# A change to a kernel

A Trainium2 kernel in raw Bass. Each change is traced through the code before it is run; then its result is given, and at the end why.

## The inputs

The reference program's inputs, by name, type and shape:

~~~text
L0_attn_a_hidden_states: float32 [2, 2048, 256]
L0_attn_a_Wq: float32 [256, 256]
L0_attn_a_Wk: float32 [256, 256]
L0_attn_a_Wv: float32 [256, 256]
L0_attn_a_Wc: float32 [256, 256]
L0_attn_a_terrace_mix: float32 [64]
L0_attn_a_index_decays: float32 [16, 64]
L0_attn_a_mega_decays: float32 [16]
L0_attn_b_w_gate: float32 [256, 4]
L0_attn_b_w_q: float32 [256, 128]
L0_attn_b_w_k: float32 [4, 256, 128]
L0_attn_b_w_v: float32 [4, 256, 256]
L0_attn_b_w_gk1: float32 [4, 256, 16]
L0_attn_b_w_gk2: float32 [4, 16, 128]
L0_attn_b_b_gk: float32 [4, 128]
L0_attn_b_w_ks: float32 [256, 128]
L0_attn_b_w_vs: float32 [256, 256]
L0_attn_b_w_gk1s: float32 [256, 16]
L0_attn_b_w_gk2s: float32 [16, 128]
L0_attn_b_b_gks: float32 [128]
L0_attn_b_w_g: float32 [256, 256]
L0_attn_b_w_o: float32 [256, 256]
L0_attn_b_norm_w: float32 [64]
L0_ffn_gate_w: float32 [16, 256]
L0_ffn_w_gate: float32 [16, 256, 128]
L0_ffn_w_up: float32 [16, 256, 128]
L0_ffn_w_down: float32 [16, 128, 256]
L0_ffn_ws_gate: float32 [256, 128]
L0_ffn_ws_up: float32 [256, 128]
L0_ffn_ws_down: float32 [128, 256]
~~~

## The kernel

This version passes the check below. Parts that the changes do not touch are left out, as marked.

~~~python
import numpy as np
import concourse.bass as bass
from concourse import mybir
from contextlib import ExitStack
F32 = mybir.dt.float32
BF16 = mybir.dt.bfloat16
U32 = mybir.dt.uint32
ALU = mybir.AluOpType
ACT = mybir.ActivationFunctionType
AX = mybir.AxisListType
ds = bass.ds
P = 128
B, L, D = 2, 2048, 256
T = B * L
KC = D // P
NT = L // P
LN_EPS = 1e-5
H, DH, SEG = 16, 16, 64
# ... lines 19 to 33 left out
    def sb(self, name, shape, dt=F32):
        return self.ctx.enter_context(self.nc.sbuf_tensor(self.tag + name, shape, dt))
    def ps(self, name, shape, dt=F32):
        return self.ctx.enter_context(self.nc.psum_tensor(self.tag + name, shape, dt))
    def sem(self, name):
        self.sems.append(self.nc.alloc_semaphore(self.tag + name))
        return self.sems[-1]
# ... lines 41 to 53 left out
def phase_project(nc, x, wq, wk, wv, q_parts, k_parts, q_full, k_tok, v_tok, terrace_mix, index_decays, mega_decays,
                  tw, eid, decay, stream, sq, sk, kh, vh, vs,
                  ident, identb, mask):
    with ExitStack() as ctx:
        m = Mem(nc, ctx, "pj_")
        G = 4
        W = G * P
# ... lines 61 to 74 left out
        part = m.sb("part", [P, 2, 4, 3, W], BF16)
        rest = m.sb("rest", [P, 2, 4, W])
        kk, vv = m.sb("kk", [P, B, H, NT * DH]), m.sb("vv", [P, B, H, NT * EV])
# ... lines 78 to 97 left out
        def _(sp):
# ... lines 99 to 111 left out
            sp.dma_start(lam_raw[:, :], mega_decays.to_broadcast([R, H])).then_inc(cin, 16)
            for n in range(NS):
# ... lines 114 to 123 left out
                if n == NSB + 2:
# ... lines 125 to 131 left out
                    sp.dma_start(vs[0:SEG, 0, EV:NT * EV], v_tok[0, SEG:P, 0:(NT - 1) * EV]).then_inc(head_in, 16)
                    sp.dma_start(vs[SEG:P, 0, :], v_tok[0, 0:SEG, :]).then_inc(head_in, 16)
                for i, j in enumerate(ORDER):
# ... lines 135 to 142 left out
                    sp.dma_start(dst[:, b * D + half:b * D + half + P, st * W:(st + 1) * W].rearrange("s p t -> p s t"),
                                 part[:, u, j, :, :]).then_inc(stored[b][u], 16)
# ... lines 145 to 162 left out
        def _(pool):
# ... lines 164 to 178 left out
            for z in range(2):
                ins = pool.tensor_copy(mask[:, z, :].rearrange("p (s c) -> p s c", s=2),
                                       mask32[:, :].unsqueeze(1).to_broadcast([P, 2, TW]))
# ... lines 182 to 187 left out
            for n in range(NS):
                u = n % 2
                for j in range(2):
                    pool.wait_ge(s_c0, 4 * n + j + 3)
                    pool.tensor_tensor(rest[:, u, j, :], full[:, u, j, :], part[:, u, j, 0, :], ALU.subtract).then_inc(g_r, 1)
                for j in range(2):
                    pool.wait_ge(s_c1, 4 * n + j + 3)
                    pool.tensor_tensor(part[:, u, j, 2, :], rest[:, u, j, :], part[:, u, j, 1, :], ALU.subtract).then_inc(g_p2, 1)
# ... lines 196 to 200 left out
        def _(dve):
# ... lines 202 to 211 left out
            def scale_of(n):
                dve.wait_ge(s_std, n + 1)
                nc.vector.reciprocal(rstd[:, n, :], std[:, n, :]).then_inc(s_rstd, 1)
# ... lines 215 to 221 left out
            for n in range(NS):
# ... lines 223 to 225 left out
                for i, j in ((0, 2), (1, 3)):
                    dve.wait_ge(s_full, 4 * n + i + 1)
                    nc.vector.tensor_copy(part[:, u, j, 0, :], full[:, u, j, :]).then_inc(s_c0, 1)
                for i, j in ((0, 2), (1, 3)):
                    dve.wait_ge(s_c0, 4 * n + i + 1)
                    nc.vector.tensor_tensor(rest[:, u, j, :], full[:, u, j, :], part[:, u, j, 0, :], ALU.subtract
                                            ).then_inc(s_r, 1)
                for i, j in ((0, 2), (1, 3)):
                    dve.wait_ge(s_r, 2 * n + i + 1)
                    nc.vector.tensor_copy(part[:, u, j, 1, :], rest[:, u, j, :]).then_inc(s_c1, 1)
                for i, j in ((2, 0), (3, 1)):
                    dve.wait_ge(s_full, 4 * n + i + 1)
                    nc.vector.tensor_copy(part[:, u, j, 0, :], full[:, u, j, :]).then_inc(s_c0, 1)
                for i, j in ((0, 2), (1, 3)):
                    dve.wait_ge(s_c1, 4 * n + i + 1)
                    nc.vector.tensor_tensor(part[:, u, j, 2, :], rest[:, u, j, :], part[:, u, j, 1, :], ALU.subtract
# ... lines 242 to 244 left out
                for i, j in ((2, 0), (3, 1)):
                    dve.wait_ge(g_r, 2 * n + j + 1)
                    nc.vector.tensor_copy(part[:, u, j, 1, :], rest[:, u, j, :]).then_inc(s_c1, 1)
# ... lines 248 to 255 left out
        def _(act):
# ... lines 257 to 260 left out
            def normalise(n):
                act.wait_ge(s_nb, n + 1)
                if n:
                    act.wait_ge(s_T, n * KC)
                for t in range(G):
                    ins = nc.scalar.activation(hn[:, t, :], x_s[:, n, t, :], ACT.Identity, bias=nbias[:, n, t:t + 1],
                                               scale=rstd[:, n, t:t + 1])
                ins.then_inc(s_hn, 1)
# ... lines 269 to 295 left out
            normalise(0)
            deviation(1)
            keep_turned(0)
            for n in range(NS):
                keep_full(n, 0)
                keep_full(n, 1)
                if n + 1 < NS:
                    normalise(n + 1)
# ... lines 304 to 373 left out
NQ = 4
KK = 3
QUADS = [(i, 7 - i, 8 + i, NT - 1 - i) for i in range(NQ)]
MISSING = 3.0e38
def phase_attend(nc, q_parts, k_parts, k_tok, v_tok, tw, eid, decay, sq, sk, kh, vh, vs, ident, identb, mask, Y, kv_dram, x, q_full, wc, kvc,
                 q0, x0, wc_s, own, state, keep):
    with ExitStack() as ctx:
# ... lines 381 to 383 left out
        NHEAD = B * H
        NG = NHEAD * NQ
# ... lines 386 to 396 left out
            return alone + paired
        units = [blocks(q) for q in range(NQ)]
        first = [sum(1 + len(u) for u in units[:q]) for q in range(NQ + 1)]
        UH = first[NQ]
        def unit(g, k):
            return g // NQ * UH + first[g % NQ] + k
        def unit_end(g):
            return unit(g, 0) + 1 + len(units[g % NQ])
        e_at = [P * t * (t - 1) // 2 for t in range(NT)]
        kvo = m.sb("kvo", [P, NT, KVW])
        E = m.sb("E", [P, P * NT * (NT - 1) // 2 + 4 * P])
        Tt = m.sb("Tt", [P, NQ, NQ, TW])
        TTs = m.sb("TTs", [P, 2, NQ * P])
        mn, rs = m.sb("mn", [P, NQ, NQ, KK]), m.sb("rs", [P, NQ, NQ, KK])
# ... lines 411 to 417 stand in the diff
        pcs_s, pcsT = m.sb("pcs_s", [P, CW]), m.sb("pcsT", [P, CW])
        kvr, kvn = m.sb("kvr", [P, KVW]), m.sb("kvn", [R, 2, DH * DH])
        den, rden = m.sb("den", [R, 1]), m.sb("rden", [R, 1])
        S = [m.ps(f"S{j}", [P, CH]) for j in range(NS_B)]
        pcs = m.ps("pcs", [P, CW])
        M = m.ps("M", [P, CW])
        s_ready = m.sem("ready")
        qk_in = [m.sem(f"qk_in{u}") for u in range(2)]
        kv_in = [m.sem(f"kv_in{u}") for u in range(2)]
        QK_LOADS, KV_LOADS = 16 * 2 * SLOTS, 16 * 4
        s_S, s_mn, s_E = m.sem("S_written"), m.sem("minima"), m.sem("E_done")
# ... lines 429 to 435 stand in the diff
        s_own, kvc_in, s_keep = m.sem("own"), m.sem("kvc_in"), m.sem("keep")
        s_den, s_kvn, ahead = m.sem("den"), m.sem("kvn"), m.sem("ahead")
        kv_out = [m.sem(f"kv_out{u}") for u in range(2)]
        block = ctx.enter_context(nc.Block())
        @block.sync
        def _(sp):
            def load_qk(n):
                u, slot = n % 2, 0
                for lo, hi in Q_PARTS:
                    for part in range(lo, hi):
                        sp.dma_start(sq[slot * DH:(slot + 1) * DH, u, :],
                                     q_parts[part, n * DH:(n + 1) * DH, :]).then_inc(qk_in[u], 16)
                        slot += 1
                slot = 0
                for part, reps in enumerate(K_REPS):
                    for _ in range(reps):
                        sp.dma_start(sk[slot * DH:(slot + 1) * DH, u, :],
                                     k_parts[part, n * DH:(n + 1) * DH, :]).then_inc(qk_in[u], 16)
                        slot += 1
            def load_kv(n):
# ... lines 456 to 458 left out
                sp.dma_start(vs[0:SEG, u, EV:NT * EV], v_tok[n, SEG:P, 0:(NT - 1) * EV]).then_inc(kv_in[u], 16)
# ... lines 460 to 462 left out
            for n in range(NHEAD):
                if n + 2 < NHEAD:
# ... lines 465 to 467 left out
                    sp.wait_ge(s_kvo, n + 1)
# ... lines 469 to 479 left out
                    sp.dma_start(wc_s[:, :, :], wc).then_inc(ahead, 16)
            sp.wait_ge(ahead, 48)
            for u in range(2):
                sp.wait_ge(kv_out[u], 16 * (NHEAD // 2))
        @block.gpsimd
        def _(pool):
            pool.memset(mn[:, :, :, :], MISSING)
            pool.memset(rs[:, :, :, :], 0.0)
            pool.memset(kvo[:, :, DH * DH:KVW], 1.0).then_inc(s_ready, 1)
            pool.memset(c2[:, :, :, :, :], 0.0).then_inc(s_ready, 1)
            pool.memset(vs[0:SEG, :, 0:EV], 0.0).then_inc(s_ready, 1)
            pool.wait_ge(s_ready, 3)
            def differences(g):
                pool.wait_ge(s_top, g + 1)
                pool.tensor_tensor(diff[:, g % 2, :, :], mn[:, g % NQ, :, :],
                                   top[:, g % 2, :].unsqueeze(2).to_broadcast([P, NQ, KK]), ALU.subtract
                                   ).then_inc(s_diff, 1)
            def weights(g):
                q = g % NQ
# ... lines 499 to 512 stand in the diff
                pool.tensor_tensor(c2[:, g % 2, :, :, PAD:PAD + 2],
                                   fi[:, :, :].unsqueeze(3).to_broadcast([P, NQ, KK, 2]),
                                   eid[:, h, :].unsqueeze(1).unsqueeze(1).to_broadcast([P, NQ, KK, 2]),
                                   ALU.mult).then_inc(s_c2, 1)
            def diag_sums(g):
                pool.wait_ge(s_E, unit(g, 0) + 1)
                w = P // 2
                pool.tensor_tensor(half[:, :, 0:w], Tt[:, g % NQ, :, SEG:SEG + w], Tt[:, g % NQ, :, SEG + w:TW], ALU.add
                                   ).then_inc(s_half, 1)
                step = 6 * g + 1
                while w > 2:
                    w //= 2
                    pool.wait_ge(s_half, step)
                    pool.tensor_tensor(half[:, :, 0:w], half[:, :, 0:w], half[:, :, w:2 * w], ALU.add).then_inc(s_half, 1)
                    step += 1
                pool.wait_ge(s_half, step)
                pool.tensor_tensor(rs[:, g % NQ, :, 0], half[:, :, 0], half[:, :, 1], ALU.add).then_inc(s_ds, 1)
            def products(n, t0, t1):
                u = n % 2
                if t0 == 0:
                    if n:
                        pool.wait_ge(kv_in[u], (n // 2 + u) * KV_LOADS)
                    if n:
                        pool.wait_ge(s_KV, n)
                k3 = kh[:, u, :].rearrange("p (t d) -> p t d", t=NT)
                v3 = vh[:, u, :].rearrange("p (t e) -> p t e", t=NT)
                for t in range(t0, t1):
                    ins = pool.tensor_tensor(kvo[:, t, 0:DH * DH].rearrange("p (d e) -> p d e", d=DH),
                                             k3[:, t, :].unsqueeze(2).to_broadcast([P, DH, DH]),
                                             v3[:, t, 0:DH].unsqueeze(1).to_broadcast([P, DH, DH]), ALU.mult)
                if t1 == NT:
                    ins.then_inc(s_kvo, 1)
            differences(0)
            diag_sums(0)
            for g in range(NG):
                n, q = divmod(g, NQ)
                weights(g)
                if q == 3:
                    products(n, 0, 5)
                elif n and q == 0:
                    products(n - 1, 5, 10)
                elif n and q == 1:
                    products(n - 1, 10, NT)
                if g + 1 < NG:
                    differences(g + 1)
                    diag_sums(g + 1)
            products(NHEAD - 1, 5, NT)
            pool.memset(own[:, :, :], 1.0).then_inc(s_own, 1)
            pool.wait_ge(s_own, 1)
            pool.affine_select(out=own[:, :, :], in_=own[:, :, :], compare_op=ALU.is_ge, fill=0.0, base=0,
                               pattern=[[-DH, HH], [0, DH]], channel_multiplier=1).then_inc(s_own, 1)
            pool.wait_ge(s_own, 2)
            pool.affine_select(out=own[:, :, :], in_=own[:, :, :], compare_op=ALU.is_ge, fill=0.0, base=DH - 1,
                               pattern=[[DH, HH], [0, DH]], channel_multiplier=-1).then_inc(s_own, 1)
            pool.wait_ge(s_own, 3)
            pool.wait_ge(kvc_in, 16)
            SS = state.shape[3]
            for n in range(2):
                for j in range(KC):
                    pool.tensor_tensor(out=state[:, n, j, :, :, :],
                                       in0=kvc[:, j, n * SS:(n + 1) * SS, :].unsqueeze(2).to_broadcast([P, SS, HH, DH]),
                                       in1=own[:, :, :].unsqueeze(1).to_broadcast([P, SS, HH, DH]), op=ALU.mult
                                       ).then_inc(s_own, 1)
            pool.wait_ge(s_own, 3 + 2 * KC)
        @block.scalar
        def _(act):
# ... lines 579 to 600 left out
            def factors(g):
                act.wait_ge(s_diff, g + 1)
                nc.scalar.activation(f[:, g % NQ, :, :], diff[:, g % 2, :, :], ACT.Exp, scale=-1.0).then_inc(s_f, 1)
# ... lines 604 to 608 left out
            def keep_pcsT(n):
                act.wait_ge(s_pT, n + 1)
                if n:
                    act.wait_ge(s_KV, n)
                nc.scalar.copy(pcsT[:, :], M[:, :]).then_inc(s_pTs, 1)
            def keep_kvr(n):
                act.wait_ge(s_KV, n + 1)
                if n:
                    act.wait_ge(s_K2, n)
                nc.scalar.copy(kvr[:, :], M[:, 0:KVW]).then_inc(s_kvr, 1)
            window_exps(0)
            for k in range(1, 1 + len(units[0])):
                exps(0, k)
            for g in range(NG):
# ... lines 623 to 640 stand in the diff
            keep_kvr(NHEAD - 1)
        @block.vector
        def _(dve):
            nc.vector.tensor_scalar(keep[:, :], tw[:, :], 1.0 / SCALE, -1.0 / SCALE, ALU.mult, ALU.add).then_inc(s_keep, 1)
            dve.wait_ge(s_ready, 1)
            def window_minima(g):
                v = unit(g, 0)
                dve.wait_ge(s_S, v + 1)
                nc.vector.tensor_reduce(
                    mn[:, g % NQ, :, 0].rearrange("p (b s) -> p b s", b=2),
                    S[v % NS_B][:, :].rearrange("p (b c) -> p b c", b=2)[:, :, 0:2 * TW].rearrange(
                        "p b (s c) -> p b s c", s=2), AX.X, ALU.min).then_inc(s_mn, 1)
            def minima(g, k):
                q = g % NQ
                v = unit(g, k)
                at = [s * KK + 1 + j for s, j, c0, w in units[q][k - 1]]
                w = units[q][k - 1][0][3]
                dve.wait_ge(s_S, v + 1)
                if len(at) == 1:
                    nc.vector.tensor_reduce(mn[:, q, :, :].rearrange("p s k -> p (s k)")[:, at[0]:at[0] + 1],
                                            S[v % NS_B][:, 0:w], AX.X, ALU.min).then_inc(s_mn, 1)
                else:
                    nc.vector.tensor_reduce(mn[:, q, :, :].rearrange("p s k -> p (s k)")[:, at[0]:at[1] + 1:at[1] - at[0]],
                                            S[v % NS_B][:, :].rearrange("p (i c) -> p i c", i=2)[:, :, 0:w], AX.X, ALU.min
                                            ).then_inc(s_mn, 1)
            def tops(g):
# ... lines 667 to 675 stand in the diff
                    dve.wait_ge(s_O, g - 1)
                nc.vector.tensor_copy(TTs[:, g % 2, :], M[:, :]).then_inc(s_TTs, 1)
            def outputs(g):
                n, q = divmod(g, NQ)
                b, h = divmod(n, H)
                o = M[:, 0:NQ * EV].rearrange("p (s e) -> p s e", s=NQ)
                dve.wait_ge(s_O, g + 1)
                nc.vector.reciprocal(inv_t[:, g % 2, :], o[:, :, DH]).then_inc(s_invt, 1)
                dve.wait_ge(s_invt, g + 1)
                for c in range(2):
                    ins = nc.vector.scalar_tensor_tensor(
                        Y[:, b * NT + c * 8 + q:b * NT + c * 8 + 8 - q:7 - 2 * q, h * DH:(h + 1) * DH], o[:, 2 * c:2 * c + 2, 0:DH], tw[:, 0:1],
                        inv_t[:, g % 2, 2 * c:2 * c + 2].unsqueeze(2).to_broadcast([P, 2, DH]), ALU.mult, ALU.mult)
                ins.then_inc(s_Y, 1)
            def normalise(n):
                u = n % 2
                dve.wait_ge(s_K2, n + 1)
                nc.vector.tensor_scalar(den[:, :], M[0:R, DH * DH:KVW], NOISE_EPS, None, ALU.add).then_inc(s_den, 1)
                dve.wait_ge(s_den, 2 * n + 1)
                nc.vector.reciprocal(rden[:, :], den[:, :]).then_inc(s_den, 1)
                dve.wait_ge(s_den, 2 * n + 2)
                if n >= 2:
                    dve.wait_ge(kv_out[u], n // 2 * 16)
                nc.vector.tensor_scalar(kvn[:, u, :], M[0:R, 0:DH * DH], rden[:, 0:1], None, ALU.mult).then_inc(s_kvn, 1)
            window_minima(0)
            for k in range(1, 1 + len(units[0])):
                minima(0, k)
            tops(0)
# ... lines 704 to 710 stand in the diff
                        normalise(n - 1)
                    break
# ... lines 713 to 726 stand in the diff
        def _(pe):
            def window(g):
                n, q = divmod(g, NQ)
                u, v = n % 2, unit(g, 0)
                if q == 0 and n:
                    pe.wait_ge(qk_in[u], (n // 2 + u) * QK_LOADS)
                if v >= NS_B:
                    pe.wait_ge(s_E, v - NS_B + 1)
                for b in range(2):
                    for x in STRIPS:
                        nc.tensor.matmul(S[v % NS_B][x, b * CW:b * CW + 2 * TW], identb[:, x],
                                         mask[:, 1 if q == 0 and b == 0 else 0, :], start=True, stop=True)
                    for s in range(2 * b, 2 * b + 2):
                        t = QUADS[q][s]
# ... lines 741 to 762 left out
            def turned(g):
                q = g % NQ
                pe.wait_ge(s_E, unit(g, 0) + 1)
                if g:
                    pe.wait_ge(s_Y, g)
                if g >= NQ and q == 2:
                    pe.wait_ge(s_pTs, g // NQ)
# ... lines 770 to 800 left out
            def sums(g, s, parts):
                n, q = divmod(g, NQ)
                t = QUADS[q][s]
                if s == 0:
                    pe.wait_ge(s_c2, g + 1)
                    if q == 0 and n:
                        pe.wait_ge(s_pc, n)
                ins = None
                if 0 in parts:
                    ins = add_to(t % 4, (t // 4 * P, t // 4 * P + P), c2[:, g % 2, s, 0, PAD - 2 * t:PAD - 2 * t + R],
                                 Tt[:, q, s, SEG:TW].unsqueeze(1), n)
                for j, (c0, w) in enumerate(chunks(t)):
                    if j not in parts:
                        continue
                    for x in range(min(4, w // P)):
                        nb = (w // P - x + 3) // 4
                        at = e_at[t] + c0 + x * P
                        ins = add_to(x, (2 * j * P, (2 * j + nb) * P),
                                     c2[:, g % 2, s, 1 + j, PAD - 2 * t:PAD - 2 * t + R],
                                     E[:, at:at + nb * 4 * P].rearrange("p (b c) -> p b c", c=4 * P)[:, :, 0:P], n)
                if s == NQ - 1 and 1 in parts:
                    ins.then_inc(s_P, 1)
            def turn_pcs(n):
                pe.wait_ge(s_pc, n + 1)
                pe.wait_ge(s_Y, min(n * NQ + NQ + 2, NG))
                if n == NHEAD - 1:
                    pe.wait_ge(s_kvn, n)
                for j in range(4):
                    for x in STRIPS:
# ... lines 830 to 847 stand in the diff
                nc.tensor.matmul(M[0:R, 0:KVW], decay[:, n % H, :], kvr[:, :], start=True, stop=True).then_inc(s_K2, 1)
# ... lines 849 to 857 stand in the diff
            for g in range(NG):
# ... lines 859 to 889 stand in the diff
        m = Mem(nc, ctx, "mg_")
        G = 2
        W = G * P
        NS = T // W
        SS = W // SEG
        LW = 2 * W
        ident = m.sb("ident", [P, P])
        kvc1 = m.sb("kvc1", [P, KC, R, DH])
        qs, x_s = m.sb("qT", [P, KC, T - LW]), m.sb("x", [P, (T - LW) // P, D])
        y = m.sb("y", [P, 2, G * D])
        yT = m.sb("yT", [P, 2, KC, W])
        lin = [m.ps(f"lin{u}", [P, G * D]) for u in range(2)]
        p_T = [m.ps(f"T{u}", [P, KC, W]) for u in range(2)]
        p_z = [m.ps(f"z{u}", [P, G * D]) for u in range(2)]
# ... lines 904 to 927 left out
        def _(pool):
# ... lines 929 to 944 left out
            for n in range(2, NS):
# ... lines 946 to 950 left out
                for j in range(KC):
                    pool.tensor_tensor(out=state[:, n % 2, j, :, :, :],
                                       in0=src[:, j, r0:r0 + SS, :].unsqueeze(2).to_broadcast([P, SS, HH, DH]),
                                       in1=own[:, :, :].unsqueeze(1).to_broadcast([P, SS, HH, DH]), op=ALU.mult
# ... lines 955 to 1004 left out
        def _(pe):
            def outputs(n):
                if n >= 2 and n % 2 == 0:
                    pe.wait_ge(q_in[n // 2], 16)
                if n >= 2:
                    pe.wait_ge(s_state, KC * (n - 1))
                    pe.wait_ge(s_y, n - 1)
                for t in range(G):
                    for j in range(KC):
                        for s in range(2):
                            ins = nc.tensor.matmul(lin[n % 2][s * SEG:(s + 1) * SEG, t * D + j * P:t * D + (j + 1) * P],
                                                   queries(n, j, t, s),
                                                   state[:, n % 2, j, 2 * t + s, :, :].rearrange("p h e -> p (h e)"),
                                                   start=True, stop=True)
                ins.then_inc(s_lin, 1)
# ... lines 1020 to 1039 left out
            outputs(0)
            outputs(1)
            turn(0)
            for n in range(NS):
                if n + 2 < NS:
                    outputs(n + 2)
# ... lines 1046 to 1057 left out
def phase_moe(nc, acc, tw, gate, w_gu, w_down, xs, yb, memory_rows, x_out, tag, hx, K):
    with ExitStack() as ctx:
# ... lines 1060 to 1062 left out
        W = G * P
# ... lines 1064 to 1100 left out
        before, step_at = m.sb("before", [P, NE]), m.sb("step_at", [P, NE])
# ... lines 1102 to 1283 left out
        def _(dve):
# ... lines 1285 to 1306 left out
            for n in range(NS):
# ... lines 1308 to 1314 left out
                nc.vector.reciprocal(sc[:, :, :], ex1[:, :, :]).then_inc(s_chain, 1)
# ... lines 1316 to 1326 left out
                nc.vector.reciprocal(tinv[:, :], tsum[:, :]).then_inc(s_chain, 1)
                nc.vector.tensor_tensor(oh[:, :, :, :].rearrange("p g j e -> p (g j) e"),
                                        iota_e[:, :].unsqueeze(1).to_broadcast([P, G * TOPK, NE]),
                                        idx_f[:, :, :].rearrange("p g j -> p (g j)").unsqueeze(2).to_broadcast(
# ... lines 1331 to 1336 left out
                nc.vector.scalar_tensor_tensor(tw[:, t0:t1, :], top[:, :, 0:TOPK], ROUTE_SCALE,
                                               tinv[:, :].unsqueeze(2).to_broadcast([P, G, TOPK]), ALU.mult,
# ... lines 1339 to 1345 left out
                nc.vector.tensor_tensor(rank[:, :, :], p_c[:, 0:G * NE].rearrange("p (g e) -> p g e", g=G),
                                        home[:, :].unsqueeze(1).to_broadcast([P, G, NE]), ALU.add).then_inc(s_chain, 1)
                dve.wait_ge(s_chain, n * CH + 9)
                nc.vector.tensor_tensor(mine[:, :, :, :], oh[:, :, :, :],
                                        rank[:, :, :].unsqueeze(2).to_broadcast([P, G, TOPK, NE]), ALU.mult
# ... lines 1351 to 1426 left out
        def _(pe):
# ... lines 1428 to 1456 left out
            def ranks(n):
# ... lines 1458 to 1464 left out
                nc.tensor.matmul(p_c[:, 0:G * NE].rearrange("p (g e) -> p g e", g=G), ones_h[:, :],
                                 run[:, u, :].unsqueeze(1).to_broadcast([P, G, NE]), start=False, stop=False)
                for t in range(G - 1):
                    ins = nc.tensor.matmul(p_c[:, (t + 1) * NE:G * NE].rearrange("p (g e) -> p g e", e=NE), ones_h[:, :],
                                           sel[:, t:t + 1, :].to_broadcast([P, G - 1 - t, NE]), start=False,
# ... lines 1470 to 1550 left out
GH, GK, GV = 4, 32, 64
# ... lines 1552 to 1554 left out
def phase_route(nc, acc, tw_f, yb, w_gate, gx, hT_dram, tw_dram, weights, w_gk1t, w_gk2, w12):
    with ExitStack() as ctx:
# ... lines 1557 to 1559 left out
        W = G * P
# ... lines 1561 to 1603 left out
        def _(sp):
# ... lines 1605 to 1618 left out
            for n in range(NS):
# ... lines 1620 to 1625 left out
                if n == 2:
                    sp.dma_start(w1t[:, :, :], w_gk1t).then_inc(low_in, 16)
                    sp.dma_start(w2[:, :, :], w_gk2).then_inc(low_in, 16)
                    for to, src in weights:
# ... lines 1630 to 1635 left out
            sp.wait_ge(weights_in, len(weights) * 16)
# ... lines 1637 to 1713 left out
        def _(dve):
# ... lines 1715 to 1738 left out
            for n in range(NS):
# ... lines 1740 to 1745 left out
                nc.vector.tensor_tensor(dist[:, :, :], logit, mx[:, :].unsqueeze(2).to_broadcast([P, G, NM]),
# ... lines 1747 to 1752 left out
                nc.vector.reciprocal(einv[:, :], esum[:, :]).then_inc(s_chain, 1)
                dve.wait_ge(s_chain, n * CH + 3)
                nc.vector.tensor_tensor(prob[:, :, 0:NM], ex[:, :, :], einv[:, :].unsqueeze(2).to_broadcast([P, G, NM]),
# ... lines 1756 to 1766 left out
                nc.vector.reciprocal(tinv[:, :], tsum[:, :]).then_inc(s_chain, 1)
                nc.vector.tensor_tensor(oh[:, :, :, :].rearrange("p g j e -> p (g j) e"),
                                        iota_m[:, :].unsqueeze(1).to_broadcast([P, G * TOPK, NM]),
                                        idx_f[:, :, :].rearrange("p g j -> p (g j)").unsqueeze(2).to_broadcast(
# ... lines 1771 to 1776 left out
                nc.vector.tensor_tensor(wts[:, :, :], top[:, :, 0:TOPK], tinv[:, :].unsqueeze(2).to_broadcast([P, G, TOPK]),
# ... lines 1778 to 1789 left out
                nc.vector.scalar_tensor_tensor(rank[:, :, :], count, -1.0, home[:, b, :].unsqueeze(1).to_broadcast([P, G, NM]),
# ... lines 1791 to 1794 left out
                nc.vector.tensor_tensor(mine[:, :, :, :], oh[:, :, :, :],
                                        rank[:, :, :].unsqueeze(2).to_broadcast([P, G, TOPK, NM]), ALU.mult
# ... lines 1797 to 1804 left out
        def _(pe):
# ... lines 1806 to 1824 left out
            def counts(n):
# ... lines 1826 to 1831 left out
                nc.tensor.matmul(p_c[:, 0:G * NM].rearrange("p (g e) -> p g e", g=G), ones_h[:, :],
                                 run[:, n, :].unsqueeze(1).to_broadcast([P, G, NM]), start=False, stop=False)
                for t in range(1, G):
                    ins = nc.tensor.matmul(p_c[:, 0:t * NM].rearrange("p (g e) -> p g e", e=NM), ones_h[:, :],
                                           sel[:, t:t + 1, :].to_broadcast([P, t, NM]), start=False, stop=(t == G - 1))
# ... lines 1837 to 1850 left out
            for n in range(NS):
                counts(n)
                if n == 0:
                    turn(1)
                if n + 1 < NS:
                    logits(n + 1)
                if n + 2 < NS:
                    turn(n + 2)
                if n == NS - 2:
                    low_rank()
def phase_gla(nc, gx, hT_dram, wq, wk, wv, w12, bg, yb, o_dram, ident, later, won, wo, nw):
    with ExitStack() as ctx:
        m = Mem(nc, ctx, "gl_")
        U = 4
# ... lines 1865 to 1871 stand in the diff
        BLOCKS = (4, 8, 16, 32, 64)
        BASE, TOP = 0, len(BLOCKS) + 1
        MASKED = (16, 8, 4)
        LEVEL = {s: 1 + i for i, s in enumerate(BLOCKS)}
        FLOOR = -26.0 * GATE_NORM
        QSCALE = float(GK) ** -0.5
        NH = 3
        NY = 3
        masks = m.sb("masks", [P, 4, P])
        masks_b = m.sb("masks_b", [P, 4, BK])
        restart = m.sb("restart", [P, UP])
        cvec, cvec_i = m.sb("cvec", [P, U, 1]), m.sb("cvec_i", [P, U, 1], mybir.dt.int32)
        hx = m.sb("hx", [P, NH, U, XW])
        flag, dst = m.sb("flag", [P, U, 1]), m.sb("dst", [P, NG, U, 1], U32)
# ... lines 1886 to 1903 left out
        def part(lo, width):
            return S[:, :, lo:lo + 2 * width].rearrange("p h (v t) -> p h v t", v=2)
        base_at, cross_at, far_at = part(0, BK), part(320, BH), part(384, BK)
        half_at = {16: part(128, BH), 8: part(192, BH), 4: part(256, BH)}
# ... lines 1908 to 1925 left out
        NOWN = own(NG)
# ... lines 1927 to 1936 left out
        def _(sp):
# ... lines 1938 to 1955 left out
            for i in range(NG):
                if not shared(i) and own(i) + NH < NOWN:
                    load(own(i) + NH)
                if i + 2 < NG and shared(i + 2):
# ... lines 1960 to 1966 left out
            for q in range(2 * NG, 2 * NG + NY):
# ... lines 1968 to 1970 left out
        def _(pool):
# ... lines 1972 to 2004 left out
            def spread(i, p):
# ... lines 2006 to 2010 left out
                for v in range(2):
                    st = state[:, chain_of(i, 2 * p + v), :]
                    ins = pool.tensor_tensor(out=bd[:, p, v, :, :], in0=st.unsqueeze(1).to_broadcast([P, GH, GV]),
                                             in1=hmask[:, :, :].to_broadcast([P, GH, GV]), op=ALU.mult)
                ins.then_inc(s_bd, 1)
            def decays(a):
                z = a % 2
                for i, s in enumerate(BLOCKS):
# ... lines 2019 to 2032 left out
                    pool.tensor_tensor(out=y1[:, :, 0:s], in0=y0[:, :, 0:s], in1=far.to_broadcast([P, UP // (2 * s), s]),
# ... lines 2034 to 2050 left out
            for i in range(NG):
# ... lines 2052 to 2055 left out
                if i + 1 < NG:
                    decays(i + 1)
                send(2 * i)
            spread(NG - 1, 1)
            send(2 * NG - 1)
        @block.scalar
        def _(act):
# ... lines 2063 to 2156 left out
            for i in range(NG):
                more = i + 1 < NG
# ... lines 2159 to 2175 left out
                if i + 2 < NG:
# ... lines 2177 to 2181 left out
            keep_y(NG - 1, 1)
        @block.vector
        def _(dve):
# ... lines 2185 to 2205 left out
            def block_sums(a):
# ... lines 2207 to 2209 left out
                nc.vector.tensor_tensor(r[:, :].rearrange("p (n r) -> p n r", r=4),
                                        c4[:, :, 3:4].to_broadcast([P, UP // 4, 4]), c4, ALU.subtract).then_inc(s_r, 1)
# ... lines 2212 to 2228 left out
            def carry(a, levels):
                z = a % 2
                for i in levels:
# ... lines 2232 to 2246 left out
                    nc.vector.tensor_tensor(x1[:, :, s:2 * s], x0[:, :, s:2 * s],
                                            pairs[:, :, 0:1].to_broadcast([P, UP // (2 * s), s]), ALU.mult).then_inc(s_Xm, 1)
            def halves(p, s):
                return small[:, p, :, :, :].rearrange("p h v (n r) -> p (h v) n r", r=2 * s)[:, :, :, s:2 * s]
            def place(p, s):
                l, n = MASKED.index(s), BK // (2 * s)
                mask = masks_b[:, l, :].bitcast(U32).rearrange("p (n r) -> p n r", r=2 * s)[:, :, s:2 * s]
                return nc.vector.copy_predicated(halves(p, s), mask.unsqueeze(1).to_broadcast([P, GH * 2, n, s]),
                                                 half_at[s].rearrange("p h v (n t) -> p h (v n) t", t=s))
            def masks_of(i, p):
# ... lines 2257 to 2260 left out
                nc.vector.tensor_tensor(small[:, p, :, :, :], base_at,
                                        masks_b[:, 3, :].unsqueeze(1).unsqueeze(1).to_broadcast([P, GH, 2, BK]),
# ... lines 2263 to 2292 left out
            for i in range(NG):
                more = i + 1 < NG
# ... lines 2295 to 2310 left out
        def _(pe):
# ... lines 2312 to 2416 left out
            def output(i, p):
# ... lines 2418 to 2428 left out
                for v in range(2):
                    u = 2 * p + v
                    for t in range(0, P, STRIP):
                        nc.tensor.matmul(O[t:t + STRIP, v * D:(v + 1) * D],
                                         X[:, i % 2, TOP, u * P + t:u * P + t + STRIP],
                                         bd[:, p, v, :, :].rearrange("p h e -> p (h e)"), start=True, stop=False)
                    for h in range(GH):
                        for t in range(0, P, STRIP):
                            ins = nc.tensor.matmul(O[t:t + STRIP, v * D + h * GV:v * D + (h + 1) * GV],
                                                   A[:, p, h, v, t:t + STRIP], V[:, i % 2, u, h * GV:(h + 1) * GV],
# ... lines 2439 to 2459 left out
            for i in range(NG):
                more = i + 1 < NG
# ... lines 2462 to 2485 left out
                if i + 2 < NG:
# ... lines 2487 to 2490 left out
                if i + 2 < NG:
                    gate(i + 2)
            output(NG - 1, 1)
RMS_EPS = 1e-5
def phase_final(nc, acc, hT_dram, o_dram, yb, ident, wg, won, tw, hT, hx):
    with ExitStack() as ctx:
        m = Mem(nc, ctx, "fn_")
        G = 4
        W = G * P
# ... lines 2500 to 2508 left out
        ss, var, inv = (m.sb(k, [P, 2, G * GH]) for k in ("ss", "var", "inv"))
# ... lines 2510 to 2516 left out
        s_g, s_silu, s_mix, s_sq, s_gated, s_inv, s_y = (
            m.sem(k) for k in ("g", "silu", "mix", "sq", "gated", "inv", "y"))
# ... lines 2519 to 2544 left out
        def _(pool):
            pool.memset(half[:, :], -0.5).then_inc(made, 1)
            pool.wait_ge(made, 1)
            for n in range(NS):
                u = n % 2
                pool.wait_ge(s_sq, n + 1)
                pool.tensor_scalar(var[:, u, :], ss[:, u, :], 1.0 / GV, RMS_EPS, ALU.mult, ALU.add).then_inc(s_inv, 1)
                pool.wait_ge(s_inv, 2 * n + 1)
                if n >= 2:
                    pool.wait_ge(s_y, n - 1)
                pool.tensor_tensor(inv[:, u, :], var[:, u, :], half[:, :], ALU.pow).then_inc(s_inv, 1)
# ... lines 2556 to 2564 left out
        def _(act):
# ... lines 2566 to 2570 left out
            def squares(n):
                act.wait_ge(s_mix, (n + 1) * G * TOPK)
                if n >= 2:
                    act.wait_ge(s_inv, 2 * n - 3)
# ... lines 2575 to 2596 left out
        def _(dve):
# ... lines 2598 to 2618 left out
            def norm(n):
                dve.wait_ge(s_inv, 2 * n + 2)
# ... lines 2621 to 2623 left out
                nc.vector.tensor_tensor(heads(y[:, n % 2, :]), heads(gated[:, n % 2, :]),
                                        inv[:, n % 2, :].unsqueeze(2).to_broadcast([P, G * GH, GV]), ALU.mult
# ... lines 2626 to 2690 left out
def build(nc, a, ctx):
# ... lines 2692 to 2695 left out
    k_tok, v_tok = scratch("k_tok", [B * H, P, NT * DH]), scratch("v_tok", [B * H, P, NT * EV])
    kv_dram = scratch("kv_sums", [B * H, DH, R, DH])
    whole = ctx.enter_context
    Y = whole(nc.sbuf_tensor("stream", [P, B * NT, D], F32))
    tw = whole(nc.sbuf_tensor("stream_tw", [P, NTT, TOPK], F32))
    with ExitStack() as shared:
# ... lines 2702 to 2706 left out
        kh = shared.enter_context(nc.sbuf_tensor("am_kh", [P, 2, NT * DH], F32))
        vh = shared.enter_context(nc.sbuf_tensor("am_vh", [P, 2, NT * EV], F32))
        vs = shared.enter_context(nc.sbuf_tensor("am_vs", [P, 2, NT * EV], F32))
# ... lines 2710 to 2729 left out
    with ExitStack() as shared:
# ... lines 2731 to 2735 left out
        with ExitStack() as kept:
# ... lines 2737 to 2740 left out
            weights = ((wq[:, :, :], a["b_wq"]), (wk[:, :, :, :], a["b_wk"]), (wv[:, :, :, :], a["b_wv"]),
                       (bg[:, :], a["b_bias"]))
            phase_route(nc, Y, tw, yb, a["b_gate"], gx, hT_dram, tw_dram, weights, a["b_gk1t"], a["b_gk2"], w12)
# ... lines 2744 to 2751 left out
def kernel(**inputs):
# ... lines 2753 to 2758 left out
    def part(prefix):
        return {k[len(prefix):]: np.asarray(v) for k, v in inputs.items() if k.startswith(prefix)}
    a, b, f = part("L0_attn_a_"), part("L0_attn_b_"), part("L0_ffn_")
# ... lines 2762 to 2796 left out
~~~

## The check

Each version is built for the chip and then run in the instruction-level simulator with its race detector on. The run must end, and the outputs must be finite and agree with the reference within bounds. A version can fail by a data race, a semaphore race, a deadlock, NaN or inf, wrong values, a read of memory that it has not written, or a refusal by the build. The simulator fills memory that was never written with NaN and refuses most reads of bytes that still belong to an earlier tile.

## Change 1, to the kernel above

~~~diff
--- before.py
+++ after.py
@@ -411,7 +411,7 @@
         top, diff = m.sb("top", [P, 2, NQ]), m.sb("diff", [P, 2, NQ, KK])
         f, fr = m.sb("f", [P, NQ, NQ, KK]), m.sb("fr", [P, NQ, KK])
         half = m.sb("half", [P, NQ, P // 2])
-        tot, inv = m.sb("tot", [P, 2, NQ]), m.sb("inv", [P, 2, NQ])
+        tot = m.sb("tot", [P, NQ])
         tot2, fi = m.sb("tot2", [P, NQ]), m.sb("fi", [P, NQ, KK])
         c2 = m.sb("c2", [P, 2, NQ, KK, 2 * PAD + 2])
         inv_t = m.sb("inv_t", [P, 2, NQ])
@@ -429,7 +429,6 @@
         s_top, s_diff, s_f = m.sem("top"), m.sem("diff"), m.sem("f")
         s_half = m.sem("half_sums")
         s_ds, s_w, s_c2 = m.sem("diag_sums"), m.sem("weights"), m.sem("c2")
-        s_tot, s_inv = m.sem("tot"), m.sem("inv")
         s_TT, s_TTs, s_O, s_invt, s_Y = m.sem("TT"), m.sem("TTs"), m.sem("OT"), m.sem("inv_t"), m.sem("Y")
         s_P, s_pc, s_pT, s_pTs = m.sem("pcs_mm"), m.sem("pcs_copy"), m.sem("pcsT_mm"), m.sem("pcsT_copy")
         s_kvo, s_KV, s_kvr, s_K2 = m.sem("kvo"), m.sem("KV"), m.sem("kvr"), m.sem("K2")
@@ -499,14 +498,14 @@
                 pool.wait_ge(s_f, g + 1)
                 pool.wait_ge(s_ds, g + 1)
                 pool.tensor_tensor(fr[:, :, :], f[:, q, :, :], rs[:, q, :, :], ALU.mult).then_inc(s_w, 1)
-                pool.wait_ge(s_w, 3 * g + 1)
+                pool.wait_ge(s_w, 4 * g + 1)
                 pool.tensor_tensor(tot2[:, :], fr[:, :, 0], fr[:, :, 1], ALU.add).then_inc(s_w, 1)
-                pool.wait_ge(s_w, 3 * g + 2)
-                pool.tensor_tensor(tot[:, g % 2, :], tot2[:, :], fr[:, :, 2], ALU.add).then_inc(s_tot, 1)
-                pool.wait_ge(s_inv, g + 1)
-                pool.tensor_tensor(fi[:, :, :], f[:, q, :, :], inv[:, g % 2, :].unsqueeze(2).to_broadcast([P, NQ, KK]),
-                                   ALU.mult).then_inc(s_w, 1)
-                pool.wait_ge(s_w, 3 * g + 3)
+                pool.wait_ge(s_w, 4 * g + 2)
+                pool.tensor_tensor(tot[:, :], tot2[:, :], fr[:, :, 2], ALU.add).then_inc(s_w, 1)
+                pool.wait_ge(s_w, 4 * g + 3)
+                pool.tensor_tensor(fi[:, :, :], f[:, q, :, :], tot[:, :].unsqueeze(2).to_broadcast([P, NQ, KK]),
+                                   ALU.divide).then_inc(s_w, 1)
+                pool.wait_ge(s_w, 4 * g + 4)
                 if g >= 2:
                     pool.wait_ge(s_P, g - 1)
                 h = g // NQ % H
@@ -623,18 +622,17 @@
                 n, q = divmod(g, NQ)
                 if g + 1 < NG:
                     window_exps(g + 1)
-                    if n and q == 3:
-                        keep_kvr(n - 1)
                     last = len(units[(g + 1) % NQ])
                     for k in range(1, 1 + last):
                         exps(g + 1, k)
-                        if k == 1:
+                        if k == 2:
                             factors(g)
-                        if n and k == 4 and q == 0:
+                        if n and k == last and q == 0:
                             keep_pcs(n - 1)
-                        if n and k == 5 and q == 1:
+                        if n and k == 4 and q == 1:
                             keep_pcsT(n - 1)
-            keep_kvr(NHEAD - 2)
+                        if n and k == last and q == 2:
+                            keep_kvr(n - 1)
             factors(NG - 1)
             keep_pcs(NHEAD - 1)
             keep_pcsT(NHEAD - 1)
@@ -667,9 +665,6 @@
                 q = g % NQ
                 dve.wait_ge(s_mn, unit_end(g))
                 nc.vector.tensor_reduce(top[:, g % 2, :], mn[:, q, :, :], AX.X, ALU.min).then_inc(s_top, 1)
-            def inverses(g):
-                dve.wait_ge(s_tot, g + 1)
-                nc.vector.reciprocal(inv[:, g % 2, :], tot[:, g % 2, :]).then_inc(s_inv, 1)
             def keep_transposed(g):
                 dve.wait_ge(s_TT, g + 1)
                 if g >= 2:
@@ -704,7 +699,6 @@
             for g in range(NG):
                 n, q = divmod(g, NQ)
                 if g + 1 == NG:
-                    inverses(g)
                     keep_transposed(g)
                     outputs(g)
                     if n:
@@ -713,14 +707,13 @@
                 window_minima(g + 1)
                 for k in range(1, 1 + len(units[(g + 1) % NQ])):
                     minima(g + 1, k)
-                    if k == 2:
+                    if k == 1:
                         keep_transposed(g)
                     if k == 3:
-                        inverses(g)
                         outputs(g)
+                    if n and k == 4 and q == 3:
+                        normalise(n - 1)
                 tops(g + 1)
-                if n and q == 3:
-                    normalise(n - 1)
             dve.wait_ge(s_keep, 1)
             normalise(NHEAD - 1)
         @block.tensor
@@ -830,18 +823,16 @@
                         ins = nc.tensor.matmul(M[x, j * P:(j + 1) * P], pcs_s[:, j * P + x.start:j * P + x.stop], ident[:, :],
                                                start=True, stop=True)
                 ins.then_inc(s_pT, 1)
-            def products(n, part):
-                if part == 0:
-                    pe.wait_ge(s_pTs, n + 1)
-                    pe.wait_ge(s_kvo, n + 1)
-                    pe.wait_ge(s_Y, min(n * NQ + NQ + 3, NG))
-                for t in range(part * NT // 2, (part + 1) * NT // 2):
+            def products(n):
+                pe.wait_ge(s_pTs, n + 1)
+                pe.wait_ge(s_kvo, n + 1)
+                pe.wait_ge(s_Y, min(n * NQ + NQ + 3, NG))
+                for t in range(NT):
                     j = t % 4
                     ins = nc.tensor.matmul(M[j * R:(j + 1) * R, 0:KVW],
                                            pcsT[:, t // 4 * P + j * R:t // 4 * P + (j + 1) * R], kvo[:, t, :],
                                            start=(t < 4), stop=(t >= NT - 4))
-                if part == 1:
-                    ins.then_inc(s_KV, 1)
+                ins.then_inc(s_KV, 1)
             def decayed(n):
                 pe.wait_ge(s_kvr, n + 1)
                 pe.wait_ge(s_Y, min(n * NQ + NQ + 4, NG))
@@ -849,9 +840,9 @@
             window(0)
             for k in range(1, 1 + len(units[0])):
                 scores(0, k)
-            def next_sums(g, s, parts):
-                if g >= 1:
-                    sums(g - 1, s, parts)
+            def sums_of(g, s, parts):
+                if g >= 0:
+                    sums(g, s, parts)
             def next_scores(g, k):
                 if g + 1 < NG and k <= len(units[(g + 1) % NQ]):
                     scores(g + 1, k)
@@ -859,31 +850,30 @@
                 n, q = divmod(g, NQ)
                 if g + 1 < NG:
                     window(g + 1)
-                if n and q == 3:
-                    products(n - 1, 1)
-                next_sums(g, 0, (0, 1))
+                sums_of(g - 2, 3, (1,))
                 next_scores(g, 1)
                 turned(g)
                 next_scores(g, 2)
-                next_sums(g, 1, (0, 1))
-                next_sums(g, 2, (0,))
+                sums_of(g - 1, 0, (0, 1))
+                sums_of(g - 1, 2, (0,))
                 next_scores(g, 3)
+                sums_of(g - 1, 1, (0, 1))
                 values(g)
-                next_sums(g, 2, (1,))
                 next_scores(g, 4)
-                next_sums(g, 3, (0, 1))
+                sums_of(g - 1, 2, (1,))
+                sums_of(g - 1, 3, (0,))
+                if n and q == 3:
+                    decayed(n - 1)
                 next_scores(g, 5)
                 if n and q == 1:
                     turn_pcs(n - 1)
                 if n and q == 2:
-                    products(n - 1, 0)
-                if n and q == 3:
-                    decayed(n - 1)
-            for s, parts in ((0, (0, 1)), (1, (0, 1)), (2, (0, 1)), (3, (0, 1))):
-                sums(NG - 1, s, parts)
+                    products(n - 1)
+            sums(NG - 2, 3, (1,))
+            for s in range(NQ):
+                sums(NG - 1, s, (0, 1))
             turn_pcs(NHEAD - 1)
-            products(NHEAD - 1, 0)
-            products(NHEAD - 1, 1)
+            products(NHEAD - 1)
             decayed(NHEAD - 1)
 def phase_merge(nc, x, q_full, Y, kvc, q0, x0, wc_s, kv_dram, own, state, keep, hx, K):
     with ExitStack() as ctx:
@@ -1865,7 +1855,7 @@
         UP = U * P
         BK = 64
         BH = BK // 2
-        STRIP = P // 4
+        STRIP = P // 2
         NCHUNK = CAP // P
         NG = NCHUNK * (B + 1)
         NSTATE = B * NM + B
~~~

### Trace

1. The hunks in order.
 - `tot` shrinks from [P,2,NQ] to [P,NQ]; `inv` goes; `s_tot`, `s_inv` go.
 - Pool `weights(g)`: four increments of `s_w` per g; `ALU.divide` replaces the multiply by `inv`.
 - ACT loop: `factors` moves to k == 2, `keep_pcs` to k == last (q 0), `keep_pcsT` to k == 4 (q 1), `keep_kvr(n-1)` to k == last (q 2); the tail `keep_kvr(NHEAD-2)` goes.
 - DVE: `inverses` goes; `keep_transposed` at k == 1; `normalise(n-1)` at k == 4, q 3.
 - PE: `products(n)` whole at q 2, `decayed` before unit 5, sums reordered, part 1 of `sums(g,3)` delayed to g+2.
 - GLA: `STRIP` 32 becomes 64.

2. Pool counts. For g=0: fr gives `s_w` 1, tot2 gives 2, tot gives 3, fi gives 4; waits 1, 2, 3, 4. For g=1: 5 to 8 against waits 5, 6, 7, 8. The last, g=127: 512. All increments are Pool's and each is awaited before the next. `tot` single: written at g+1 after the wait on fi of g (4g+4). Closed. Shapes: f [P,4,3], tot broadcast [P,4,3]. Both inputs are SBUF. `ALU.divide` on Pool: `ALU.pow` is used there in `phase_final`; the Trainium skill does not say which ALU operations Pool's elementwise path takes. tot is positive because the row minimum gives exp(0) times a sum at least 1.

3. Unit counts. `QUADS` for q is (q, 7-q, 8+q, 15-q). `blocks` is left out, so `len(units[q])` is not printed. Passing code used k == 5 at q 1, that is units[2], and k == 4 at q 0, units[1]. So lengths there are at least 5 and 4. `keep_pcsT` at k == 4 for units[2] therefore runs. `normalise` at k == 4, q 3 needs units[0] at least 4. The chunk widths are at most CH, two columns per tile. For q=0, t=15 has 15 blocks of earlier keys (1920 columns), t=8 has 1024, t=7 has 896, t=0 none; `mn` has KK-1 = 2 off-diagonal chunks per tile. With chunk ≤ 1024: t=15 two chunks (1024, 896), t=8 one (1024), t=7 one (896): 4 chunks. For q=1, t=1: 128, t=6: 768, t=9: 1152 (1024+128), t=14: 1792 (1024+768): 6 chunks, with pairing 128s and 768s possibly giving fewer. units[1] at least 4: 1024, 1024, pair 128, pair 768 (if a pair fits half, 512 each, 768 does not) so 5. For q=2: 256; 640; 1024+256; 1024+640: 5. q=3: 384; 512; 1024+384; 1024+512: pairs give 4. For units[0] no pair is ≤512, so 4. The lengths are 4, 5, 5, 4.

4. M bank traffic: order of PE writes to M and of its readers. M holds turned, values, turn_pcs, products, decayed. For g with q 1 (say g=5, n=1): turned(5), values(5), turn_pcs(0), then in g=6 turned(6). In `turned`, `if g >= NQ and q == 2: pe.wait_ge(s_pTs, g // NQ)` gives s_pTs ≥ 1 at g=6: pcsT read before M is rewritten. products(0) at the end of g=6 (q 2): waits `s_Y` ≥ min(0+4+3,128)=7, outputs(6) done. Then g=7: turned(7) writes M. It must wait for `keep_kvr(0)`, the reader of products. Previously part 1 came at q 3 before turned, and lines 770 on are left out, but a wait in the old code for kvr at q 3 must have existed for M.

5. Does that hold? In the old order, products part 0 at the end of g=6 wrote M with start, part 1 at g=7 before turned(7), then turned(7) overwrote M. So the old `turned` needed a wait on `s_kvr` at q 3. Lines 770 on are not touched by the diff, hence the same gate serves. Then decayed(0): `pe.wait_ge(s_kvr, 1)`, `s_Y` ≥ min(8,128)=8. That is outputs(7).

6. decayed in g=7 now stands before scores(g+1,5), after scores(8,4). Who produces `s_Y` 8? DVE outputs(7) at k == 3 of the g=7 loop, needing values(7), which PE issued earlier. minima(8,1..3) need scores 1 to 3, issued earlier. Closed. Then next M writer: turned(8), waiting `s_Y` ≥ 8 and for M's read by normalise(0) of `s_K2`. normalise(0) at DVE k == 4 of g=7, after minima(8,4), whose scores are issued before decayed. Next keep_transposed(8) comes later on DVE. Is turned(8) gated by `s_kvn`? Old code: decayed also preceded turned(g+1), normalise after `tops`, so the gate existed in left-out lines. units[0] has 4, so k == 4 exists and normalise runs.

7. Cycle test on ACT. keep_kvr(0) now at q 2: ACT in g=6, after exps(7, last=4). It waits s_KV ≥ 1, from products(0) at the end of PE g=6, which waits pTs 1, kvo 1, Y 7. ACT's exps(7,k) need scores(7,k), all issued before. Y 7: DVE outputs(6) at k == 3 of g=6, needs values(6), which needs TTs(6) and no later ACT work. kvo 1: Pool products(0,10,NT) at g=5, n=1, q=1, after weights(5), which needs factors(5), ACT g=5 k == 2. Closed. window(7) in PE g=6 and PE g=7 window(8) needs s_E of old units, already done.

8. keep_pcs(0) at g=4, after exps(5,5). It waits s_P. s_P for g=3 comes from `sums(3,3,(1,))`; `if s == NQ - 1 and 1 in parts` now is issued at iteration g=5: `sums_of(g - 2, 3, (1,))` right after window(5+1) and before scores(6,1). ACT at g=4 after exps(5,5) waits for s_P ≥ 4. PE at g=5: window(6) first. Does window(6) need ACT? v=unit(6,0), wait `s_E` ≥ v-NS_B+1: units before it, all already through exps(5,5) at the latest. So closed: sums(3,3) needs c2 of 3, Pool. Then pe waits nothing on ACT's later work. In units: E of g=3 must survive until iteration 5.

9. That is the key new lifetime: sums part 1 at s=3 for group g-2 reads `E[:, at:at + ...]` with `e_at[t]`, t = QUADS[q][3] = 15-q. E is indexed by t, one slot for each t, rewritten once every four groups. Group g-2's tile is overwritten by exps(g+2), issued by ACT in loop g+1. What orders that write behind the read? `exps` (lines 579-600) is left out; but exps(g+2,k) follows scores(g+2,k), written by PE in iteration g+1, after sums_of(g-2,3) in iteration g. MATMULs complete in program order per the Trainium skill's TensorE page, so the s_S wait covers it. `Tt` uses q as slot and part 0 runs at g+1 likewise; read at iteration g+1, written at g+3. Closed.

10. c2 has two slots: `if g >= 2: pool.wait_ge(s_P, g - 1)` before writing c2[g%2]. weights(g) needs s_P ≥ g-1, that is sums(g-2,3,(1,)), issued at PE iteration g, after window(g+1). So no c2 overwrite. Deadlock? PE iteration g sums(g-1) needs c2 g, Pool weights(g-1), needs s_P g-2, from sums(g-3), iteration g-1. Closed. Order within s: `sums(g-1,0)` waits `s_c2`; sum part (g-2,3,(1,)) comes later than that. Is s_P order right when q 0 starts a new head? `add_to` writes pcs with n for start flags. At g=5, head 0's last part (3,3,1) is issued at iteration 5 start, before sums(4,0), whose `if q == 0 and n: pe.wait_ge(s_pc, n)` waits keep_pcs(0). Head separation holds: sums(4,*) are issued after it.

11. `start`/`stop` in add_to lie in 770-800, left out. It might count calls or depend on an order of writes per zero region. Order inside a group formerly: s0(0,1), s1(0,1), s2(0), s2(1), s3(0,1). Now s0(0,1), s2(0), s1(0,1), s2(1), s3(0), then s3(1) late. For q=0: s0 is t=0 part 0, s2 is t=8 part 0 at column band 8 % 4 = 0, t//4 = 2; s1 is t=7, band 3, chunk 0 x 0 to 3. If the first write per strip is tracked dynamically, order does not matter. If fixed as first by static order, bands 1 and 2 first written by s1's chunk still precede s2(1). Band 0: first s0 both ways. Band 3: s1 part 0 (t=7) both ways. So first writers per band are unchanged. Last writers only affect stop.

12. DVE: keep_transposed(g) at k == 1 waits s_TT from turned(g), issued after scores(g+1,1). Closed. Removed `inverses` leaves `outputs` with s_O. ACT factors at k == 2 waits diff(g), Pool's, needing tops(g): earlier. Pool weights(g) needs factors(g) after exps(g+1,2), whose scores precede sums(g-1). Closed.

13. Tail: turn_pcs(31) waits s_pc 32, s_Y 128; keep_kvr(30) ran in loop g=126 (n=31, q 2), so the removed tail call is covered. The last normalise(30) is in the `g + 1 == NG` branch, decayed(30) is in iteration 127. turn_pcs waits `s_kvn` 31. Closed.

14. GLA STRIP = 64: output at partitions 0 and 64 in O[t:t+64], moving `bd` [P, 256], stationary 64 columns. The second reads A[..., t:t+64] with V. Bands 0 and 64 cover two quadrants each; first_mm clears both for the bank. Groups start with full D per v: if O's two v slices share a bank, v=1's start at t clears v=0's bits, after v=0's h loop is complete. Same as before. Any unprinted use of STRIP elsewhere cannot be settled; full-height K keeps the sum identical.

15. The riskiest change is the late `sums(g-2,3,(1,))`; the s_P wait in `weights` and PE order into `scores` close it. Left-out gates in `turned` and the build's acceptance of Pool divide remain the doubts. The forecast is a pass.

Verdict before the run: it passes the check (chance of passing: 77 in 100).

### Result

The version was refused by the build.

~~~text
AssertionError: tensor_tensor on nc.gpsimd: divide with in0 dt.float32, in1 dt.float32 and out dt.float32 has no Pool-engine datapath: with a floating-point out the Pool engine runs only pow, or add, subtract and mult on floating-point inputs (neuron-cc: NCC_IBIR766 "the Pool engine only supports pow/add/subtract/mult for float TensorTensor", or NCC_IXCG966 / NCC_IXCG083 when in0 is a 32- or 64-bit integer); use nc.vector.tensor_tensor
  line 2712, in build: phase_attend(nc, q_parts, k_parts, k_tok, v_tok, gate_w, eid, decay, sq, sk, kh, vh, vs, ident, identb, mask, Y,
  line 483, in phase_attend: @block.gpsimd
  line 548, in _: weights(g)
  line 506, in weights: pool.tensor_tensor(fi[:, :, :], f[:, q, :, :], tot[:, :].unsqueeze(2).to_broadcast([P, NQ, KK]),
~~~

## Trying a fix

The build refuses the `fi` line of `weights`, where change 1 put `ALU.divide` on `pool.tensor_tensor`. All three operands are float32, and the message says that with a floating-point output Pool runs only pow, or add, subtract and mult on floating-point inputs. Step 2 inferred divide from the `ALU.pow` of `phase_final`, which the message shows to be no evidence for divide. The repair has to supply the quotient from permitted operations. Raising the sum to -1.0 and multiplying keeps the chain on Pool, as the change intended; moving it to `nc.vector` would bring back the exchange that the change removed. The power can go into `tot2`, already read by then. It makes five increments of `s_w` per group instead of four. No other printed Pool line uses divide.

~~~diff
--- before.py
+++ after.py
@@ -412,5 +412,5 @@
         f, fr = m.sb("f", [P, NQ, NQ, KK]), m.sb("fr", [P, NQ, KK])
         half = m.sb("half", [P, NQ, P // 2])
-        tot = m.sb("tot", [P, NQ])
+        tot, minus = m.sb("tot", [P, NQ]), m.sb("minus", [P, NQ])
         tot2, fi = m.sb("tot2", [P, NQ]), m.sb("fi", [P, NQ, KK])
         c2 = m.sb("c2", [P, 2, NQ, KK, 2 * PAD + 2])
@@ -485,4 +485,5 @@
             pool.memset(mn[:, :, :, :], MISSING)
             pool.memset(rs[:, :, :, :], 0.0)
+            pool.memset(minus[:, :], -1.0)
             pool.memset(kvo[:, :, DH * DH:KVW], 1.0).then_inc(s_ready, 1)
             pool.memset(c2[:, :, :, :, :], 0.0).then_inc(s_ready, 1)
@@ -499,12 +500,14 @@
                 pool.wait_ge(s_ds, g + 1)
                 pool.tensor_tensor(fr[:, :, :], f[:, q, :, :], rs[:, q, :, :], ALU.mult).then_inc(s_w, 1)
-                pool.wait_ge(s_w, 4 * g + 1)
+                pool.wait_ge(s_w, 5 * g + 1)
                 pool.tensor_tensor(tot2[:, :], fr[:, :, 0], fr[:, :, 1], ALU.add).then_inc(s_w, 1)
-                pool.wait_ge(s_w, 4 * g + 2)
+                pool.wait_ge(s_w, 5 * g + 2)
                 pool.tensor_tensor(tot[:, :], tot2[:, :], fr[:, :, 2], ALU.add).then_inc(s_w, 1)
-                pool.wait_ge(s_w, 4 * g + 3)
-                pool.tensor_tensor(fi[:, :, :], f[:, q, :, :], tot[:, :].unsqueeze(2).to_broadcast([P, NQ, KK]),
-                                   ALU.divide).then_inc(s_w, 1)
-                pool.wait_ge(s_w, 4 * g + 4)
+                pool.wait_ge(s_w, 5 * g + 3)
+                pool.tensor_tensor(tot2[:, :], tot[:, :], minus[:, :], ALU.pow).then_inc(s_w, 1)
+                pool.wait_ge(s_w, 5 * g + 4)
+                pool.tensor_tensor(fi[:, :, :], f[:, q, :, :], tot2[:, :].unsqueeze(2).to_broadcast([P, NQ, KK]),
+                                   ALU.mult).then_inc(s_w, 1)
+                pool.wait_ge(s_w, 5 * g + 5)
                 if g >= 2:
                     pool.wait_ge(s_P, g - 1)
~~~

Every operation is now one that the message permits. Five increments per group meet waits 5g+1 to 5g+5, and `tot2` is rewritten only after its read is awaited. `minus` is filled before the `s_ready` increments, like `rs`, and takes no more space than the removed `inv`. The remaining risk is a fault hidden by the refusal: the blocks after Pool's in this phase, the new PE order against left-out gates, or `STRIP` at 64. Chance of passing: 80 in 100.

The patched version passed the check.

The run confirms that the build accepts `ALU.pow` there and that the scores of this simulator check, values and races included, hold for the patched version, which was not run on a chip. The patch cures the fault and keeps the quotient on Pool. It gives up one instruction and one wait per group. DVE's `nc.vector.reciprocal`, which the passing code used, was another place. The reordering and `STRIP` passed together; no run tested either alone.

## Why change 1 failed

With a floating-point out, Pool's `tensor_tensor` takes a short list of operations; the build's message gives that list. Before the change, these lines kept within it: Pool formed the sum, DVE's `inverses(g)` took the reciprocal behind `s_tot`, and Pool multiplied by `inv` after waiting for `s_inv`. The change replaced that exchange with `ALU.divide` on Pool, which is not on the list. The patched version has no such exchange either, and it passes because pow and mult are on the list. The refusal comes before any semaphore, schedule or value can matter.

On a chip. The build refuses this version, so no program exists and nothing reaches a chip.

The trace in hindsight. Step 2 went wrong. It reached the instruction, took the `ALU.pow` in `phase_final` as support, and moved on to the sign of `tot`. That one ALU operation runs on Pool says nothing about another. Step 15 kept "the build's acceptance of Pool divide" as a remaining doubt but ranked it below the schedule.

Step 10 also misstates an order: it says that the part (g-2,3,(1,)) comes later than `sums(g-1,0)`, but in iteration g `sums_of(g - 2, 3, (1,))` is issued before `sums_of(g - 1, 0, (0, 1))`, as the same step says correctly for g=5. This slip had no part in the refusal.

Step 11 wrongly says that the first writers per band are unchanged. With 0 in `parts`, `sums` adds chunk 0 as well as the diagonal part. On the widths that step 3 infers, chunk 0 of t=8 is 1024 columns wide, so `add_to(x, ...)` reaches bands 0 to 3. For q=0, s2(0) now stands before s1, so it and no longer s1 is the first to write bands 1, 2 and 3. Whether that order matters depends on how `add_to`, which is left out, sets its start flags. The patched version has the same order and passed, and this slip had no part in the refusal either.

The printed code gave a warning, though not the rule itself. Every `pool.tensor_tensor` in the passing kernel whose operation is printed uses add, subtract, mult or pow. The passing `weights` sent `tot` to DVE for a reciprocal and waited for it, a round trip through two semaphores that a legal Pool divide would have made needless. In `phase_final`, Pool obtains an inverse root with `half` set to -0.5 and `ALU.pow`; the patched version uses the same form with -1.0.

The failing version's count in step 2 agrees with the printed lines: four `s_w` increments per g, 512 at the end. The patched version has five, 640 at the end. The unit lengths in step 3 rest on an unprinted chunk width, so they are likely, not shown.

To carry over. When a change gives a floating-point Pool `tensor_tensor` a new ALU operation, check that exact operation against what the build accepts there (pow, add, subtract, mult) before tracing its semaphores. A removed hand-off to another engine is a reason to ask what that engine was needed for.
